# A change to a kernel

A Trainium2 kernel in raw Bass. Each change is traced through the code before it is run; then its result is given, and at the end why.

## The inputs

From the reference program:

~~~python
kernel_name = 'mk_adaln_attn_ffn_d1_seqx_r4_2db937'
~~~

The reference program's inputs, by name, type and shape:

~~~text
x: float32 [32, 64, 1024]
cond_128: float32 [32, 128]
fside_S_0: float32 [64]
L0_cond_W0: float32 [128, 128]
L0_cond_b0: float32 [128]
L0_cond_W1: float32 [128, 128]
L0_cond_b1: float32 [128]
L0_cond_W2: float32 [128, 8]
L0_cond_b2: float32 [8]
L0_cond_weight: float32 [8, 64, 64, 1]
L0_cond_bias_k: float32 [8, 64]
L0_attn_w_attn: float32 [3072, 1024]
L0_attn_w_proj: float32 [1024, 1024]
L0_attn_adapter_wte: float32 [10, 1024]
L0_attn_gating: float32 [1]
L0_cond2_weight: float32 [64, 16, 9]
L0_cond2_c_weight: float32 [64, 128]
L0_ffn_W_base: float32 [1024, 1024]
L0_ffn_b_base: float32 [1024]
L0_ffn_W_router: float32 [8, 1024]
L0_ffn_A: float32 [8, 16, 1024]
L0_ffn_B: float32 [8, 1024, 16]
~~~

## The kernel

This version passes the check below. Parts that the changes do not touch are left out, as marked.

~~~python
from contextlib import ExitStack
import numpy as np
import concourse.bass as bass
from concourse import mybir
F32 = mybir.dt.float32
F32R = mybir.dt.float32r
U32 = mybir.dt.uint32
ALU = mybir.AluOpType
ACT = mybir.ActivationFunctionType
AX = mybir.AxisListType.X
ds = bass.ds
P = 128
NB, NC, L = 32, 64, 1024
TOK = NB * NC
HD = 32
GH = P // HD
NG = L // P
UT = 512
NU = TOK // UT
UB = UT // NC
UP = UB // 2
KC = L // P
NP = NB // 2
NA = 10
NE, RANK = 8, 16
# ... lines 26 to 28 left out
KW = 2 * NC + 2 * NA
PH = 8
CONV = NC // CG
NF = L + NE * RANK + NE
HALF, KH = L // 2, KC // 2
NJ = NP // 2
NPROD = 7
A11, S1, A22, S2, A12, S4, S3, A21 = range(8)
WEIGHT_SLOT = (0, 3, 4, 5, 1, 2, 6)
B11, B21, B22, T1, T4, T2, T3 = range(NPROD)
NPREP, PREP = 16, HALF // 2
HIDDEN = NE * RANK + NE
# ... lines 41 to 44 left out
Q_, K_, V_ = 0, 1, 2
# ... lines 46 to 48 left out
def wait(eng, sem, value):
    if not isinstance(value, int) or value > 0:
        eng.wait_ge(sem, value)
def split_passes(hi_l, lo_l, hi_r, lo_r):
    return ((hi_l, hi_r), (hi_l, lo_r), (lo_l, hi_r))
class Space:
    def __init__(self, nc, prefix, at):
        self.nc, self.prefix, self.at = nc, prefix, at
# ... lines 57 to 63 left out
def mixing(nc, ctx, d, psum, z, z_f, z_raw, ctx_dram, aggb_dram, first_weights, places):
    wst, whi, wlo, whi_f, w_first, w_hi, w_lo = first_weights
    tiny_at, small_at, aggT_at, x_at, aggb_at = places
    bank = [psum[:, 512 * i:512 * (i + 1)] for i in range(8)]
    small_bank, turned_bank, agg_psum = bank[7], bank[3], bank[5:7]
    def sem(name):
        return ctx.enter_context(nc.semaphore(name))
    sb = Space(nc, "m", tiny_at).take
# ... lines 72 to 77 left out
    ident = sb("ident", [NB, NB])
# ... lines 79 to 83 left out
    sb = Space(nc, "m", small_at).take
# ... lines 85 to 92 left out
    NX = len(x_at)
# ... lines 94 to 117 left out
    x_in = [sem(f"m_x_in{j}") for j in range(NX)]
# ... lines 119 to 134 left out
        def load_x(sp, i):
            if i >= NX:
                sp.wait_ge(z_mm, i - NX + 1)
            sp.dma_start(xbuf[i % NX][:], d["x"][2 * i:2 * i + 2].rearrange("b c l -> (b c) l")).then_inc(x_in[i % NX], 16)
# ... lines 139 to 225 left out
    class Vector:
# ... lines 227 to 260 left out
        def weight_lo(dve, x):
            dve.wait_ge(w_hi[x], 1)
            dve.tensor_tensor(wlo[:, :, x, :], wst[:, :, x, :], whi_f[:, :, x, :], ALU.subtract).then_inc(w_lo[x], 1)
        def add(dve, i):
# ... lines 265 to 267 left out
            if i % 2 == 0:
                dve.tensor_tensor(raw_place(i), psum[:, 0:1024].rearrange("p (c t) -> p c t", t=P),
                                  bias.broadcast_to([P, KC, P]), ALU.add).then_inc(z_sum, 1)
            else:
                for half in range(2):
                    add = dve.tensor_tensor(raw_place(i)[:, 4 * half:4 * half + 4, :],
                                            slot_bank(i, half).rearrange("p (c t) -> p c t", t=P),
                                            bias.broadcast_to([P, 4, P]), ALU.add)
                add.then_inc(z_sum, 1)
        def low(dve, i):
            dve.wait_ge(z_hi, i + 1)
            dve.tensor_tensor(z_place(z, i, 1), raw_place(i), z_place(z_f, i, 0), ALU.subtract).then_inc(z_lo, 1)
# ... lines 280 to 286 stand in the diff
        def sem(name):
            return ctx.enter_context(nc.semaphore(name))
        Z = 2 * KC * UT * 4
        FORM = 2 * KH * HALF * 4
        def at(name, place, shape, dt=F32):
            return Space(nc, "f", place).take(name, shape, dt)
# ... lines 293 to 295 left out
        wform = [at(f"wform{i}", place, [P, 2, KH, HALF], F32R)
                 for i, place in enumerate([zbase + FORM * i for i in (0, 1, 2, 3, 6, 7)] + [wide_at])]
        PART = KH * P * 4
        act_hi = [at(f"act_hi{f}", acts_at + 2 * PART * f, [P, KH, P], F32R) for f in range(8)]
        act_lo = [at(f"act_lo{f}", acts_at + 2 * PART * f + PART, [P, KH, P], F32R) for f in range(8)]
        act_sum = [at(f"act_sum{f}", acts_at + 2 * PART * f + PART, [P, KH, P]) for f in range(8)]
        raw = at("raw", staged_at, [P, 2, KC, P])
        xt = [at("xt0", staged_at + 4 * PART, [P, L]), at("xt1", acts_at + 2 * PART * A21, [P, L])]
        s1 = at("s1", spare_at, [P, HALF])
# ... lines 305 to 308 left out
        prep_lo = at("prep_lo", staged_at, [P, NPROD, PREP], F32R)
        prep_hi = at("prep_hi", staged_at + NPROD * PREP * 4, [P, 5, PREP], F32R)
        adapters_at = zbase + NU * Z + 3 * KC * 3 * P * 4
# ... lines 312 to 314 left out
        prep_hi_two = adapters.take("prep_hi_two", [P, 2, PREP], F32R)
        both = Space(nc, "", adapters.at)
        ident = both.take("ident", [P, P])
# ... lines 318 to 322 left out
        sb = attn.take
# ... lines 324 to 351 left out
        pairs = Space(nc, "f", both.at)
        sb = pairs.take
        x1 = sb("x1", [P, 2, L])
        xn = sb("xn", [P, 2, L])
# ... lines 356 to 367 stand in the diff
        we = sb("we", [P, 2, 3, NE])
        hw = at("hw", staged_at + 4 * PART, [P, 2, P])
        hwThi = at("hwThi", staged_at + 4 * PART + 2 * P * 4, [P, 2, P], F32R)
        hwTlo = at("hwTlo", staged_at + 4 * PART + 4 * P * 4, [P, 2, P], F32R)
        assert attn.at <= nc.sbuf_usable_end and pairs.at <= nc.sbuf_usable_end
        bS, bY, bQ, bK, bV = bank[0:4], bank[4], bank[5], bank[6], bank[7]
        bAT, bPT, bAD = bS[0], bS[1:3], bS[3]
        SW = 2 * P
        score_slots = psum[:, 0:2 * UP * SW].rearrange("p (j c) -> p j c", c=SW)
        AKT, AVS = 2 * P, 3 * P
# ... lines 378 to 384 stand in the diff
        wte_lo = sem("a_wte_lo")
        mm_done = {Q_: sem("a_q_mm"), K_: sem("a_k_mm"), V_: sem("a_v_mm")}
# ... lines 387 to 391 left out
        v_tr = sem("a_v_tr")
# ... lines 393 to 409 left out
        aprobs = sem("a_aprobs")
# ... lines 411 to 422 left out
        y_copied = sem("a_y_copied")
# ... lines 424 to 426 left out
        edges = sem("f_edges")
        prep_in = sem("f_prep_in")
# ... lines 429 to 435 stand in the diff
        wh_lo = sem("f_wh_lo")
        lora_in = sem("f_lora_in")
# ... lines 438 to 442 left out
        x_in = [sem(f"f_x_in{t}") for t in range(2)]
# ... lines 444 to 446 left out
        prod = sem("f_prod")
        s1_set = sem("f_s1")
        v2_set = sem("f_v2")
        u22_set = sem("f_u22")
        u21_set = sem("f_u21")
        w12_set = sem("f_w12")
        row1_set = sem("f_row1")
# ... lines 454 to 464 stand in the diff
        hw_tr = sem("f_hw_tr")
        hwT_hi = sem("f_hwT_hi")
        hwT_set = sem("f_hwT_set")
        lora_mm = sem("f_lora_mm")
        stored = [sem(f"f_stored{t}") for t in range(2)]
# ... lines 470 to 487 left out
        def prep_at(n):
            g, u = n // NU, n % NU
            if n == NG * NU - 2:
                return NPREP - 1
            return 2 * g + u - 1 if n > 0 and u < 2 else None
        def prep_part(k):
            return k // 8, k % 8 // 2, k % 2
        def plain(f):
            t, half = {A11: (0, 0), A12: (0, 1), A21: (1, 0), A22: (1, 1)}[f]
            return raw[:, t, KH * half:KH * (half + 1), :]
        def ffn(G):
            return G >= NJ
# ... lines 500 to 509 left out
        def x_of(G, t):
            return xn[:, t, :] if ffn(G) else xt[t][:]
        @block.sync
        def _(sp):
            mix_sync.begin(sp)
            mix_sync.load_x(sp, 4)
            for dst, src in ((wte, "wteT"), (cosT, "cos"), (sinT, "sin"), (mask, "mask"), (ident, "ident"),
                             (gate, "gate"), (asel, "asel"), (amask, "amask"), (afold, "afold"), (alow, "alow")):
                sp.dma_start(dst[:], d[src]).then_inc(consts, 16)
# ... lines 519 to 521 left out
            sp.wait_ge(z_mm, NP)
            for dst, src in ((iota, "iota"), (bbase, "bbase"), (toep, "toep")):
                sp.dma_start(dst[:], d[src]).then_inc(fconsts, 16)
            def store_y(g, u):
                sp.wait_ge(y_copied, NU * g + u + 1)
                sp.dma_start(y_dram[u * UP:(u + 1) * UP, :, ds(g, 1), :].rearrange("i p a t -> p i (a t)"),
                             ysb[:].rearrange("p (i t) -> p i t", i=UP)).then_inc(y_out, 16)
            def load_prep(k, first_use):
                if first_use:
                    for x in (Q_, K_, V_):
                        sp.wait_ge(w_lo[x], k // 2 + 1 if k == 0 else (k + 1) // 2 + 1)
                gemm, c, h = prep_part(k)
                for r, (s0, s1, ds_) in enumerate(((B11, T1, 3), (B21, B22, 1))):
                    rows = (d["wprojT"][c + KH * r] if gemm == 0 else d["wffnT"][c + KH * r])[:, 0:L]
# ... lines 536 to 579 stand in the diff
            def unit_step(g, u):
                n = NU * g + u
                if n and prep_at(n - 1) is not None:
                    store_prep(prep_at(n - 1))
                if prep_at(n) is not None:
# ... lines 585 to 595 stand in the diff
                if t == 0:
                    sp.wait_ge(row1_set, 2 * G + 2)
                else:
                    sp.wait_ge(row2_set, G + 1)
# ... lines 600 to 608 stand in the diff
                wait(sp, conv_mm, 2 * (p - 1) if p >= 2 else 0)
                for f in range(PH):
                    q, u = (f - TAPS // 2) % PH, int(f < TAPS // 2)
                    sp.dma_start(x8[p % 2][CG * f:CG * (f + 1), :, u:u + L // PH],
                                 x1_dram[p].rearrange("(g c) (q m) -> c g q m", c=CG, q=PH)[:, :, q, :]
                                 ).then_inc(x8_in[p % 2], 16)
            def store_out(G, t):
                row_ready(G, t)
                p = 2 * (G - NJ) + t
# ... lines 618 to 626 stand in the diff
                    put_aside(G - 1, 0)
                    put_aside(G - 1, 1)
                load_y(G + 1)
                load_x(G + 1, 1)
# ... lines 631 to 640 stand in the diff
            def turn_group():
# ... lines 642 to 674 stand in the diff
            turn_group()
# ... lines 676 to 678 left out
            sp.wait_ge(y_out, 16 * NG * NU)
            for t in range(2):
                sp.wait_ge(stored[t], 16 * NJ)
        @block.gpsimd
        def _(pool):
# ... lines 684 to 687 left out
            pool.memset(aprob[:].bitcast(F32), 0.0).then_inc(cleared, 1)
# ... lines 689 to 706 stand in the diff
        def _(pe):
            mix_tensor.begin(pe)
            def attend_scores(m, groups):
# ... lines 710 to 716 left out
                for s in range(UP):
                    for b in range(2):
                        for t in range(2):
                            heads = slice(2 * HD * t, 2 * HD * (t + 1))
                            at = (s % 2) * SW
                            mm = pe.matmul(bS[2 * t + s // 2][NC * b:NC * b + NC, at:at + KW],
# ... lines 723 to 726 left out
            def attend_transposes(m):
                pe.wait_ge(aprobs, 2 * m + 2)
                for i in range(UP):
                    tr = pe.transpose(bAT[:, i * P:(i + 1) * P], aprob[:, i, :].bitcast(F32),
# ... lines 731 to 733 left out
                for t, dst in enumerate(bPT):
                    pe.wait_ge(probs, 2 * m + t + 1)
                    for j in range(4):
                        tr = pe.transpose(dst[:, j * P:(j + 1) * P],
                                          prob[t][:, 2 * j:2 * j + 2, :].rearrange("p h k -> p (h k)"), ident[:])
                    tr.then_inc(p_tr, 1)
            def attend_values(m, groups):
# ... lines 741 to 747 left out
                for s in range(UP):
                    for b in range(2):
                        for hp in range(2):
                            mm = pe.matmul(y[2 * HD * hp:2 * HD * (hp + 1), (2 * s + b) * NC:(2 * s + b + 1) * NC],
# ... lines 752 to 758 left out
            def project_chunk(x, dst, g, u, c):
# ... lines 760 to 763 left out
                for i, (w, zs) in enumerate(split_passes(whi, wlo, z[:, u, 0, c, :], z[:, u, 1, c, :])):
                    mm = pe.matmul(dst, w[:, c, x, :], zs,
# ... lines 766 to 776 left out
            def project_adapter(g, n):
# ... lines 778 to 780 left out
                for c in range(KC):
                    for i, w in enumerate((whi, wlo)):
                        mm = pe.matmul(bAD[:, 0:2 * P], wte2[:, c * 2 * NA:c * 2 * NA + P],
# ... lines 784 to 807 left out
            def product(G, i):
# ... lines 809 to 825 left out
                for c in range(KH):
                    for n, (a, w) in enumerate(split_passes(act_hi[i], act_lo[i], 0, 1)):
                        mm = pe.matmul(prod_bank[i][:], a[:, c, :], wform[i][:, w, c, :],
                                       start=(i < 4 and c == 0 and n == 0), stop=(c == KH - 1 and n == 2),
                                       skip_group_check=True)
                mm.then_inc(prod, 1)
            def convolve(p):
# ... lines 833 to 837 left out
                for b in range(2):
                    for g in range(CONV):
                        for j in range(2):
                            o = 512 * b + P * g
                            mm = pe.matmul(bConv[:, o:o + P], x8[p % 2][:, CONV * b + g, j:j + P], toep[:, g, j, :],
                                           start=(j == 0), stop=(j == 1))
                    mm.then_inc(conv_mm, 1)
            def hidden(G):
# ... lines 846 to 869 stand in the diff
                    mm = pe.matmul(dst[:], h[:, t, :], w[:, part, :], start=False, stop=True, skip_group_check=True)
                mm.then_inc(lora_mm, 1)
# ... lines 872 to 931 left out
        def _(act):
# ... lines 933 to 944 left out
            def split_hi(x, g, n):
# ... lines 946 to 949 left out
                act.activation(whi[:, :, x, :], wst[:, :, x, :], ACT.Copy).then_inc(w_hi[x], 1)
# ... lines 951 to 956 left out
            def attend_copies(m):
                act.wait_ge(a_tr, m + 1)
                wait(act, y_mm, m)
                act.activation(aT[:], bAT[:], ACT.Copy).then_inc(aT_copied, 1)
                for t, src in enumerate(bPT):
                    act.wait_ge(p_tr, 2 * m + t + 1)
                    act.activation(pT[t][:].rearrange("p s q -> p (s q)"), src[:], ACT.Copy).then_inc(pT_copied, 1)
            def y_copy(m):
                act.wait_ge(y_mm, m + 1)
                wait(act, y_out, 16 * m)
# ... lines 967 to 973 stand in the diff
                act.activation(prep_hi_two[:], prep_raw[:, 5:7, :], ACT.Copy).then_inc(prep_hi_set, 1)
            def high(G, f):
                if f == A21:
                    act.wait_ge(v2_set, NJ)
                    wait(act, hidden_mm, G - NJ)
                elif G:
                    act.wait_ge(prod, NPROD * (G - 1) + f + 1)
                if f in (S1, S2, S4, S3):
                    act.wait_ge(act_summed, 4 * G + 1 + (S1, S2, S4, S3).index(f))
                    src = act_sum[f][:]
                else:
                    if ffn(G):
                        act.wait_ge(conv_set, 4 * (G - NJ) + (2 if f in (A11, A12) else 4))
                    else:
                        act.wait_ge(y_in, 16 * (G + 1))
                    src = plain(f)
                act.activation(act_hi[f][:], src, ACT.Copy).then_inc(act_hi_set, 1)
            def first_share(G):
                act.wait_ge(prod, NPROD * G + 1)
                wait(act, v2_set, G)
                act.activation(s1[:], bA[:], ACT.Copy).then_inc(s1_set, 1)
# ... lines 995 to 1000 stand in the diff
                if att:
# ... lines 1002 to 1013 left out
                if u == 0:
                    act.wait_ge(akv_mm, g + 1)
                    wait(act, ak_tr, g)
                    act.activation(akv[:], bAD[0:2 * NA, 0:2 * P], ACT.Copy).then_inc(akv_copied, 1)
# ... lines 1018 to 1023 left out
                if u == 0:
                    act.wait_ge(ak_tr, g + 1)
                    wait(act, scores, 2 * n)
                    for h in range(GH):
                        at = 2 * NC + h % 2 * NA
# ... lines 1029 to 1064 left out
            next_forms(1)
            def group(G):
# ... lines 1067 to 1084 stand in the diff
                group(G)
        @block.vector
        def _(dve):
            mix_vector.begin(dve)
            mix_vector.add(dve, 0)
# ... lines 1090 to 1123 left out
            def attend_softmax(m):
# ... lines 1125 to 1153 left out
                dve.tensor_reduce(astat[:, 1, :], atmp[:], AX, ALU.add).then_inc(asum, 1)
# ... lines 1155 to 1163 left out
                flat = atmp[:].rearrange("p (t i h) a -> p t i (h a)", t=2, i=UP)
                dve.tensor_copy(parts[:, 0], flat).then_inc(aprob_hi, 1)
# ... lines 1166 to 1172 stand in the diff
                    wait(dve, prep_sum, done)
                    dve.tensor_tensor(part[:, dst, :], part[:, a, :], part[:, b, :], ALU.subtract).then_inc(prep_sum, 1)
                take(T3, B22, T1, 0)
# ... lines 1176 to 1181 stand in the diff
                    dve.wait_ge(prep_hi_set, 3 * k + n + 1)
                    dve.tensor_tensor(prep_lo[:, s0:s1_, :], prep_raw[:, s0:s1_, :], hi.bitcast(F32), ALU.subtract
                                      ).then_inc(prep_lo_set, 1)
            def add_up(G, f):
                if G:
                    dve.wait_ge(prod, NPROD * (G - 1) + f + 1)
# ... lines 1188 to 1191 left out
                if f == S1:
                    ins = dve.tensor_tensor(act_sum[S1][:], plain(A21), plain(A22), ALU.add)
                elif f == S2:
                    dve.wait_ge(act_summed, 4 * G + 1)
                    ins = dve.tensor_tensor(act_sum[S2][:], act_sum[S1][:], plain(A11), ALU.subtract)
                elif f == S4:
                    dve.wait_ge(act_summed, 4 * G + 2)
                    ins = dve.tensor_tensor(act_sum[S4][:], plain(A12), act_sum[S2][:], ALU.subtract)
                else:
                    ins = dve.tensor_tensor(act_sum[S3][:], plain(A11), plain(A21), ALU.subtract)
                ins.then_inc(act_summed, 1)
            def low(G, f):
                dve.wait_ge(act_hi_set, form_count(form_order, f, G))
                src = act_sum[f][:] if f in (S1, S2, S4, S3) else plain(f)
# ... lines 1206 to 1214 stand in the diff
                dve.wait_ge(v2_set, G + 1)
                dve.wait_ge(prod, NPROD * G + 2)
                dve.tensor_tensor(u2[:, 1, :], bC[:], u2[:, 1, :], ALU.add).then_inc(u22_set, 1)
            def share21(G):
                if ffn(G):
                    dve.wait_ge(lora_mm, 4 * (G - NJ) + 3)
                else:
                    dve.wait_ge(prod, NPROD * G + 3)
                dve.wait_ge(v2_set, G + 1)
                dve.tensor_tensor(u2[:, 0, :], bD[:], u2[:, 0, :], ALU.add).then_inc(u21_set, 1)
            def share12(G):
                dve.wait_ge(prod, NPROD * G + 4)
                dve.wait_ge(v2_set, G + 1)
# ... lines 1228 to 1241 stand in the diff
                                         other.rearrange("p (m q) -> p m q", q=PH), ALU.add)
            def out11(G):
                if ffn(G):
                    dve.wait_ge(lora_mm, 4 * (G - NJ) + 1)
                else:
                    dve.wait_ge(prod, NPROD * G + 5)
                out_half(G, 0, 0, bA, x_of(G, 0)[:, 0:HALF]).then_inc(row1_set, 1)
            def out12(G):
                if ffn(G):
                    dve.wait_ge(lora_mm, 4 * (G - NJ) + 2)
                else:
                    dve.wait_ge(prod, NPROD * G + 6)
                dve.wait_ge(w12_set, G + 1)
                out_half(G, 0, 1, bC, w12[:]).then_inc(row1_set, 1)
            def row2(G):
                dve.wait_ge(prod, NPROD * G + 7)
                dve.wait_ge(u21_set, G + 1)
                out_half(G, 1, 0, bB, u2[:, 0, :])
                out_half(G, 1, 1, bB, u2[:, 1, :]).then_inc(row2_set, 1)
            def convolved(p):
                t = p % 2
                dve.wait_ge(ctxb_in[t], 16 * (p // 2 + 1))
                for b in range(2):
                    dve.wait_ge(conv_mm, 2 * p + b + 1)
                    dve.tensor_tensor(
# ... lines 1267 to 1269 left out
                        .broadcast_to([P, CONV, PH, CG]), ALU.add).then_inc(conv_set, 1)
            def router(G):
                base = ROUTE_ALL * (G - NJ)
                count = [0]
                def done(ins):
                    ins.then_inc(route, 1)
                    count[0] += 1
# ... lines 1277 to 1292 stand in the diff
                then(dve.reciprocal(rs[:, :, 3:4], rs[:, :, 2:3]))
                then(dve.tensor_scalar(rs[:, :, 6:7], rs[:, :, 3:4], LORA_SCALE, None, ALU.mult))
                then(dve.tensor_tensor(rs[:, :, 7:8], rs[:, :, 1:2], rs[:, :, 6:7], ALU.mult))
                for t in range(2):
                    for k in range(2):
                        done(dve.tensor_scalar(we[:, t, k, :], iota[:], rs[:, t, 4 + k:5 + k], rs[:, t, 6 + k:7 + k],
                                               ALU.is_equal, ALU.mult))
                dve.wait_ge(route, base + count[0])
                then(dve.tensor_tensor(we[:, :, 2, :], we[:, :, 0, :], we[:, :, 1, :], ALU.add))
                assert count[0] == ROUTE_ALL
# ... lines 1303 to 1317 stand in the diff
                add_up(0, S4)
                add_up(0, S3)
                for f in (A11, S1, A22, A12):
                    low(0, f)
                dve.wait_ge(act_summed, 4)
                for f in (S2, S4):
                    low(0, f)
                low(0, S3)
            def unit_step(g, u):
                n = NU * g + u
                if n == 0:
# ... lines 1329 to 1331 left out
                    mix_vector.weight_lo(dve, V_)
                    mix_on(UP + 4, NP - 5)
                if n == 1:
# ... lines 1335 to 1340 stand in the diff
                rotate(Q_, bQ, qr, n, ((scores, 2 * n),), n)
                if n == 0:
                    mix_on(NP - 1, NP)
                if n == 1:
                    mix_vector.low(dve, NP - 1)
                    dve.memset(x8[0][0:P // 2, :, 0:1], 0.0).then_inc(edges, 1)
                    dve.memset(x8[0][P // 2:P, :, L // PH:L // PH + 1], 0.0).then_inc(edges, 1)
# ... lines 1348 to 1351 left out
                if u == 0:
# ... lines 1353 to 1356 left out
                    dve.tensor_scalar(avh[:], avs[:], alow[:, 0:1], None, ALU.mult).then_inc(avh_set, 1)
                    dve.wait_ge(avh_set, g + 1)
# ... lines 1359 to 1365 stand in the diff
                unit_step(n // NU, n % NU)
            attend_softmax(NG * NU - 1)
            def group(G):
# ... lines 1369 to 1417 left out
                if G == 1:
                    dve.wait_ge(y_copied, NG * NU)
                    dve.memset(x8[1][0:P // 2, :, 0:1], 0.0).then_inc(edges, 1)
                    dve.memset(x8[1][P // 2:P, :, L // PH:L // PH + 1], 0.0).then_inc(edges, 1)
                if G == 2:
                    dve.wait_ge(lora_in, 16)
# ... lines 1424 to 1442 stand in the diff
        zbase = -(-nc.sbuf_base // 32) * 32
        z = ctx.enter_context(nc.sbuf_tensor("z", [P, NU, 2, KC, UT], F32R))
        wst = ctx.enter_context(nc.sbuf_tensor("w_st", [P, KC, 3, P], F32))
        whi = ctx.enter_context(nc.sbuf_tensor("w_hi", [P, KC, 3, P], F32R))
        wlo = ctx.enter_context(nc.sbuf_tensor("w_lo", [P, KC, 3, P], F32R))
        w_in = ctx.enter_context(nc.semaphore("w_in"))
        w_first = {x: ctx.enter_context(nc.semaphore(f"w_first{x}")) for x in (Q_, K_, V_)}
# ... lines 1450 to 1456 stand in the diff
    cos = np.cos(angle).astype(np.float32).T
    sin = np.sin(angle).astype(np.float32).T
    q, k = np.arange(P)[:, None] % NC, np.arange(NC)[None, :]
    row, part = np.arange(P) % (GH * NA), np.arange(P) // (GH * NA)
    return {
        "asel": ((row[None, :] % NA == np.arange(2 * NA)[:, None] % NA) & (part < 3)[None, :]).astype(np.float32),
# ... lines 1463 to 1514 left out
~~~

## The check

Each version is built for the chip and then run in the instruction-level simulator with its race detector on. The run must end, and the outputs must be finite and agree with the reference within bounds. A version can fail by a data race, a semaphore race, a deadlock, NaN or inf, wrong values, a read of memory that it has not written, or a refusal by the build. The simulator fills memory that was never written with NaN and refuses most reads of bytes that still belong to an earlier tile.

## Change 1, to the kernel above

~~~diff
--- before.py
+++ after.py
@@ -280,7 +280,7 @@
     def clear(pool):
         pool.memset(aggT[:], 0.0).then_inc(cleared, 1)
     return (Sync, clear, Tensor, Scalar, Vector), ctx_out, z_mm, z_sum, z_lo
-def program(nc, d, psum, z, zbase, y_dram, x1_dram, xn_dram, w_forms, ctx_dram, aggb_dram, weights, out):
+def program(nc, d, psum, z, zbase, y_dram, x1_dram, w_forms, ctx_dram, aggb_dram, weights, out):
     wst, whi, wlo, whi_f, w_first, w_in, w_hi, w_lo = weights
     bank = [psum[:, 512 * i:512 * (i + 1)] for i in range(8)]
     with ExitStack() as ctx:
@@ -356,12 +356,11 @@
         loraB = sb("loraB", [P, 3, HALF])
         loraBlo = at("loraBlo", loraB.manual_sbuf_range[0], [P, 3, HALF], F32R)
         loraBhi = sb("loraBhi", [P, 3, HALF], F32R)
-        wh = sb("wh", [P, KC, HIDDEN])
-        whlo = at("whlo", wh.manual_sbuf_range[0], [P, KC, HIDDEN], F32R)
-        whhi = sb("whhi", [P, KC, HIDDEN], F32R)
+        wh = sb("wh", [P, KC, 2, HIDDEN])
+        wh_both = at("wh_both", wh.manual_sbuf_range[0], [P, KC, 2, HIDDEN], F32R)
         x8 = [x8, sb("x8_next", [P, 2 * CONV, L // PH + 1])]
         ctxb = [sb(f"ctxb{t}", [P, P]) for t in range(2)]
-        lg = sb("lg", [P, 2, NE])
+        hid = at("hid", adapters_at, [P, 2, HIDDEN])
         top = sb("top", [P, 2, 8])
         topi = sb("topi", [P, 2, 8], U32)
         rs = sb("rs", [P, 2, 8])
@@ -378,7 +377,9 @@
         AR = GH * NA
         bA, bC, bD, bB = bank[6], bank[5], bank[4], bank[7]
         prod_bank = (bA, bC, bD, bB, bA, bC, bB)
-        bConv, bH, bT = psum[:, 0:2 * 512], bank[2], bank[3]
+        bConv = psum[:, 0:2 * 512]
+        bHT = psum[:, 2 * 512:4 * 512].rearrange("p (t n) -> p t n", t=2)
+        HT = 512 - P
         consts = sem("a_consts")
         cleared = sem("a_cleared")
         wte_hi = sem("a_wte_hi")
@@ -429,7 +430,8 @@
         prep_sum = sem("f_prep_sum")
         prep_hi_set = sem("f_prep_hi")
         prep_lo_set = sem("f_prep_lo")
-        prep_out = sem("f_prep_out")
+        prep_lo_out = sem("f_prep_lo_out")
+        prep_hi_out = sem("f_prep_hi_out")
         wform_in = [sem(f"f_wform_in{i}") for i in range(NPROD)]
         wh_in = sem("f_wh_in")
         wh_hi = sem("f_wh_hi")
@@ -454,11 +456,12 @@
         row2_set = sem("f_row2")
         xn_set = sem("f_xn_set")
         x1_out = [sem(f"f_x1_out{t}") for t in range(2)]
-        xn_out = [sem(f"f_xn_out{t}") for t in range(2)]
         x8_in = [sem(f"f_x8_in{t}") for t in range(2)]
         conv_mm = sem("f_conv_mm")
         conv_set = sem("f_conv_set")
         hidden_mm = sem("f_hidden_mm")
+        hid_lo = sem("f_hid_lo")
+        hid_set = sem("f_hid_set")
         route = sem("f_route")
         route_exp = sem("f_route_exp")
         hw_set = sem("f_hw_set")
@@ -536,44 +539,46 @@
                     sp.dma_start(prep_raw[:, s0:s1 + 1:ds_, :],
                                  rows.rearrange("p (s n) -> p s n", s=2)[:, :, PREP * h:PREP * (h + 1)]).then_inc(prep_in, 16)
             def store_prep(k):
+                gemm, c, h = prep_part(k)
                 sp.wait_ge(prep_lo_set, 3 * (k + 1))
-                gemm, c, h = prep_part(k)
-                for part, s0, s1, src in ((0, 0, 5, prep_hi), (0, 5, 7, prep_hi_two), (1, 0, 7, prep_lo)):
+                for done, part, s0, s1, src in ((prep_lo_out, 1, 0, 7, prep_lo), (prep_hi_out, 0, 0, 5, prep_hi),
+                                                (prep_hi_out, 0, 5, 7, prep_hi_two)):
                     sp.dma_start(w_forms[gemm, s0:s1, :, part, c, PREP * h:PREP * (h + 1)].rearrange("s p n -> p s n"),
-                                 src[:].bitcast(F32)).then_inc(prep_out, 16)
-                sp.wait_ge(prep_out, 48 * (k + 1))
-            def load_form(gemm, i):
-                if gemm:
-                    sp.wait_ge(prod, NPROD * (NJ - 1) + i + 1)
-                sp.dma_start(wform[i][:].bitcast(F32), w_forms[gemm, WEIGHT_SLOT[i]]).then_inc(wform_in[i], 16)
+                                 src[:].bitcast(F32)).then_inc(done, 16)
+                sp.wait_ge(prep_lo_out, 16 * (k + 1))
+            def load_form(i):
+                sp.dma_start(wform[i][:].bitcast(F32), w_forms[0, WEIGHT_SLOT[i]]).then_inc(wform_in[i], 16)
             def load_y(G):
                 wait(sp, act_summed, 4 * G)
                 sp.wait_ge(y_out, 16 * (NU * (NG - 1) + G // 2 + 1))
                 sp.dma_start(raw[:], y_dram[2 * G:2 * G + 2].rearrange("i p k t -> p i k t")).then_inc(y_in, 16)
             def load_x(G, t):
+                p = 2 * (G % NJ) + t
                 if ffn(G):
-                    sp.wait_ge(xn_out[t], 16 * NJ)
+                    sp.wait_ge(x1_out[t], 16 * NJ)
+                    wait(sp, stored[t], 16 * (G - NJ))
+                    sp.dma_start(x1[:, t, :], x1_dram[p]).then_inc(x_in[t], 16)
+                    return
                 if t == 0:
                     wait(sp, row1_set, 2 * G - 1 if G else 0)
                 else:
                     wait(sp, v2_set, G)
-                p = 2 * (G % NJ) + t
-                rows = xn_dram[p] if ffn(G) else d["x"][2 * p:2 * p + 2].rearrange("b c l -> (b c) l")
-                sp.dma_start(x_of(G, t), rows).then_inc(x_in[t], 16)
+                sp.dma_start(xt[t][:], d["x"][2 * p:2 * p + 2].rearrange("b c l -> (b c) l")).then_inc(x_in[t], 16)
             def load_ctx(p):
                 wait(sp, conv_set, 2 * (p - 1) if p >= 2 else 0)
                 sp.dma_start(ctxb[p % 2][:], ctx_dram[:, p * P:(p + 1) * P].broadcast_to([P, P])).then_inc(ctxb_in[p % 2], 16)
             def early(u):
                 if u == 1:
                     sp.wait_ge(mm_done[V_], NU * (NG - 1) + 1)
-                    load_form(0, 0)
-                    load_form(0, 1)
+                    load_form(0)
+                    load_form(1)
                 if u == 2:
                     sp.wait_ge(mm_done[V_], NU * (NG - 1) + 2)
-                    load_form(0, 2)
-                    load_form(0, 3)
+                    load_form(2)
+                    load_form(3)
                 if u == NU - 1:
                     sp.wait_ge(mm_done[V_], NU * NG - 1)
+                    sp.wait_ge(prep_hi_out, 32 * NPREP)
                     load_y(0)
                     load_x(0, 0)
                     load_x(0, 1)
@@ -585,11 +590,16 @@
                     load_prep(prep_at(n), u == 0 or n == 1)
                 if last(g):
                     early(u)
+                if n == NG * NU - 1:
+                    sp.wait_ge(mm_done[V_], NU * NG)
+                    for i in range(4, NPROD):
+                        load_form(i)
                 if not first(g, u):
                     store_y(*((g, u - 1) if u else (g - 1, NU - 1)))
                 if u == 2 and not last(g):
                     for x in (Q_, K_, V_):
                         sp.wait_ge(w_lo[x], g + 1)
+                    sp.wait_ge(prep_hi_out, 32 * (prep_at(n - 1) + 1))
                     sp.dma_start(wst[:], d["wqkvT"][ds(g + 1, 1)].rearrange("a p k x c -> p (a k) x c")
                                  ).then_inc(w_in, 16)
             def row_ready(G, t):
@@ -600,9 +610,6 @@
             def put_aside(G, t):
                 row_ready(G, t)
                 sp.dma_start(x1_dram[2 * G + t], x1[:, t, :]).then_inc(x1_out[t], 16)
-            def keep(G, t):
-                sp.wait_ge(xn_set, 2 * G + t + 1)
-                sp.dma_start(xn_dram[2 * G + t], xn[:, t, :]).then_inc(xn_out[t], 16)
             def spread(p):
                 load_ctx(p)
                 sp.wait_ge(x1_out[p % 2], 16 * (p // 2 + 1))
@@ -618,9 +625,6 @@
                 sp.dma_start(out[2 * p:2 * p + 2].rearrange("b c l -> (b c) l"), x1[:, t, :]).then_inc(stored[t], 16)
             for n in range(NG * NU):
                 unit_step(n // NU, n % NU)
-            sp.wait_ge(mm_done[V_], NU * NG)
-            for i in range(4, NPROD):
-                load_form(0, i)
             store_y(NG - 1, NU - 1)
             def proj_group(G):
                 if G >= 1:
@@ -631,10 +635,7 @@
                 if G == 0:
                     sp.wait_ge(y_out, 16 * NG * NU)
                     sp.dma_start(loraB[:, 0:2, :], d["loraB"].rearrange("p (s n) -> p s n", s=2)).then_inc(lora_in, 16)
-                    sp.dma_start(wh[:], d["wffnT"][:, :, L:NF].rearrange("q p n -> p q n")).then_inc(wh_in, 16)
-                if G >= 1:
-                    keep(G - 1, 0)
-                    keep(G - 1, 1)
+                    sp.dma_start(wh[:, :, 1, :], d["wffnT"][:, :, L:NF].rearrange("q p n -> p q n")).then_inc(wh_in, 16)
                 if G in (1, 2):
                     spread(G - 1)
                 load_x(G + 1, 0)
@@ -642,33 +643,20 @@
                 G = NJ - 1
                 put_aside(G - 1, 0)
                 put_aside(G - 1, 1)
-                load_form(1, 0)
-                keep(G - 1, 0)
-                load_form(1, 1)
-                keep(G - 1, 1)
-                load_form(1, 2)
-                load_form(1, 3)
                 spread(2)
-                load_form(1, 4)
                 spread(3)
-                load_form(1, 5)
                 put_aside(G, 0)
-                load_form(1, 6)
+                load_x(G + 1, 0)
                 put_aside(G, 1)
-                keep(G, 0)
-                load_x(G + 1, 0)
-                keep(G, 1)
                 load_x(G + 1, 1)
             def ffn_group(G):
                 if G > NJ:
+                    load_x(G, 0)
                     store_out(G - 1, 1)
-                if G < 2 * NJ - 1:
-                    load_x(G + 1, 1)
+                    load_x(G, 1)
                 if G < 2 * NJ - 2:
                     spread(2 * (G - NJ + 2))
                     spread(2 * (G - NJ + 2) + 1)
-                if G < 2 * NJ - 1:
-                    load_x(G + 1, 0)
                 store_out(G, 0)
             for G in range(NJ - 1):
                 proj_group(G)
@@ -689,18 +677,16 @@
             pool.wait_ge(z_mm, NP)
             pool.memset(vbd[:], 0.0).then_inc(cleared, 1)
             def add_bias(G, t):
-                if t == 0:
-                    pool.wait_ge(row1_set, 2 * G + 2)
-                else:
-                    pool.wait_ge(row2_set, G + 1)
-                wait(pool, xn_out[t], 16 * G)
+                pool.wait_ge(x_in[t], 16 * (G + 1))
+                if G > NJ and t == 0:
+                    pool.wait_ge(row1_set, 2 * G - 1)
+                if G > NJ and t == 1:
+                    pool.wait_ge(v2_set, G)
                 pool.tensor_tensor(xn[:, t, :].rearrange("p (m q) -> p q m", q=PH),
                                    x1[:, t, :].rearrange("p (q m) -> p q m", q=PH),
                                    bbase[:].rearrange("p (m q) -> p q m", q=PH), ALU.add).then_inc(xn_set, 1)
             pool.wait_ge(fconsts, 16 * NFCONST)
-            pool.wait_ge(v_tr, NG * NU)
-            pool.wait_ge(aprobs, 2 * NG * NU)
-            for G in range(NJ):
+            for G in range(NJ, 2 * NJ):
                 for t in range(2):
                     add_bias(G, t)
         @block.tensor
@@ -846,24 +832,24 @@
                 j = G - NJ
                 if j == 0:
                     pe.wait_ge(wh_lo, 1)
-                wait(pe, hw_set, j)
+                    pe.wait_ge(y_copied, NG * NU)
+                wait(pe, hid_set, j)
+                wait(pe, hwT_set, j)
                 for t, halves in enumerate(((A11, A12), (A21, A22))):
                     for half, f in enumerate(halves):
                         pe.wait_ge(act_set, form_count(low_order, f, G))
                         for c in range(KH):
-                            for n, (a, w) in enumerate(split_passes(act_hi[f], act_lo[f], whhi, whlo)):
-                                mm = pe.matmul(bH[:, HIDDEN * t:HIDDEN * (t + 1)], a[:, c, :], w[:, KH * half + c, :],
-                                               start=(half == 0 and c == 0 and n == 0),
-                                               stop=(half == 1 and c == KH - 1 and n == 2))
+                            w = wh_both[:, KH * half + c, :, :]
+                            pe.matmul(bHT[:, t, 0:2 * HIDDEN], act_hi[f][:, c, :], w.rearrange("p s n -> p (s n)"),
+                                      start=(half == 0 and c == 0), stop=False, skip_group_check=True)
+                            mm = pe.matmul(bHT[:, t, 0:HIDDEN], act_lo[f][:, c, :], w[:, 0, :],
+                                           start=False, stop=(half == 1 and c == KH - 1), skip_group_check=True)
                 mm.then_inc(hidden_mm, 1)
             def turn_hidden(G):
                 j = G - NJ
-                if j == 0:
-                    pe.wait_ge(y_copied, NG * NU)
                 pe.wait_ge(hw_set, j + 1)
-                wait(pe, hwT_set, j)
                 for t in range(2):
-                    tr = pe.transpose(bT[:, P * t:P * (t + 1)], hw[:, t, :], ident[:])
+                    tr = pe.transpose(bHT[:, t, HT:512], hw[:, t, :], ident[:])
                 tr.then_inc(hw_tr, 1)
             def low_rank(G, dst, t, part):
                 for h, w in split_passes(hwThi, hwTlo, loraBhi, loraBlo):
@@ -967,7 +953,7 @@
                 act.activation(ysb[:], y_bank(m)[:], ACT.Copy).then_inc(y_copied, 1)
             def prep_high(k):
                 act.wait_ge(prep_in, 32 * (k + 1))
-                wait(act, prep_out, 48 * k)
+                wait(act, prep_hi_out, 32 * k)
                 act.activation(prep_hi[:, 0:3, :], prep_raw[:, 0:3, :], ACT.Copy).then_inc(prep_hi_set, 1)
                 act.wait_ge(prep_sum, 4 * (k + 1))
                 act.activation(prep_hi[:, 3:5, :], prep_raw[:, 3:5, :], ACT.Copy).then_inc(prep_hi_set, 1)
@@ -995,6 +981,15 @@
             def next_forms(G):
                 for f in form_order(G)[:-1]:
                     high(G, f)
+                    if G == NJ and f == A12:
+                        load_form(4)
+                    if G == NJ and f == A21:
+                        load_form(5)
+                    if G == NJ and f == S4:
+                        load_form(6)
+            def load_form(i):
+                act.wait_ge(prod, NPROD * (NJ - 1) + i + 1)
+                act.dma_start(wform[i][:].bitcast(F32), w_forms[1, WEIGHT_SLOT[i]]).then_inc(wform_in[i], 16)
             def unit_step(g, u):
                 n = NU * g + u
                 att = not first(g, u)
@@ -1067,18 +1062,24 @@
                 j = G - NJ
                 high(G, S3)
                 if ffn(G):
+                    act.wait_ge(hidden_mm, j + 1)
+                    wait(act, hw_set, j)
+                    act.activation(hid[:], bHT[:, :, HIDDEN:2 * HIDDEN], ACT.Copy).then_inc(hid_lo, 1)
                     act.wait_ge(route, ROUTE_EXP + ROUTE_ALL * j)
                     act.activation(rs[:, :, 1:2], rs[:, :, 0:1], ACT.Exp).then_inc(route_exp, 1)
                 first_share(G)
                 if ffn(G):
                     act.wait_ge(hw_tr, j + 1)
                     wait(act, lora_mm, 4 * j)
-                    act.activation(hwThi[:].rearrange("p t k -> p (t k)"), bT[:, 0:2 * P], ACT.Copy).then_inc(hwT_hi, 1)
+                    act.activation(hwThi[:], bHT[:, :, HT:512], ACT.Copy).then_inc(hwT_hi, 1)
+                if G == NJ - 1:
+                    for i in range(4):
+                        load_form(i)
                 if G < 2 * NJ - 1:
                     next_forms(G + 1)
                 if G == 2:
                     act.wait_ge(wh_in, 16)
-                    act.activation(whhi[:], wh[:], ACT.Copy).then_inc(wh_hi, 1)
+                    act.activation(wh_both[:, :, 0, :], wh[:, :, 1, :], ACT.Copy).then_inc(wh_hi, 1)
                     act.wait_ge(lora_diff, 1)
                     act.activation(loraBhi[:], loraB[:], ACT.Copy).then_inc(lora_hi, 1)
             for G in range(1, 2 * NJ):
@@ -1166,7 +1167,7 @@
                 dve.wait_ge(aprob_hi, m + 1)
                 dve.tensor_tensor(parts[:, 1], flat, parts[:, 0].bitcast(F32), ALU.subtract).then_inc(aprobs, 1)
                 dve.tensor_copy(parts[:, 2], parts[:, 0].bitcast(F32)).then_inc(aprobs, 1)
-            def prep(k):
+            def prep_sums(k):
                 dve.wait_ge(prep_in, 32 * (k + 1))
                 part = prep_raw
                 def take(dst, a, b, done):
@@ -1176,6 +1177,7 @@
                 take(T1, T1, B11, 0)
                 take(T2, B22, T1, 4 * k + 2)
                 take(T4, B21, T2, 4 * k + 3)
+            def prep_low(k):
                 for n, (s0, s1_, hi) in enumerate(((0, 3, prep_hi[:, 0:3, :]), (3, 5, prep_hi[:, 3:5, :]),
                                                    (5, 7, prep_hi_two[:]))):
                     dve.wait_ge(prep_sum, 4 * (k + 1))
@@ -1206,9 +1208,15 @@
                 dve.tensor_tensor(act_lo[f][:], src, act_hi[f][:].bitcast(F32), ALU.subtract).then_inc(act_set, 1)
             def shares(G):
                 dve.wait_ge(s1_set, G + 1)
-                dve.wait_ge(x_in[0], 16 * (G + 1))
+                if ffn(G):
+                    dve.wait_ge(xn_set, 2 * (G - NJ) + 1)
+                else:
+                    dve.wait_ge(x_in[0], 16 * (G + 1))
                 dve.tensor_tensor(w12[:], s1[:], x_of(G, 0)[:, HALF:L], ALU.add)
-                dve.wait_ge(x_in[1], 16 * (G + 1))
+                if ffn(G):
+                    dve.wait_ge(xn_set, 2 * (G - NJ) + 2)
+                else:
+                    dve.wait_ge(x_in[1], 16 * (G + 1))
                 dve.tensor_tensor(u2[:], x_of(G, 1).rearrange("p (s n) -> p s n", s=2),
                                   s1[:].rearrange("p (s n) -> p s n", s=1).broadcast_to([P, 2, HALF]), ALU.add
                                   ).then_inc(v2_set, 1)
@@ -1228,14 +1236,9 @@
                 dve.tensor_tensor(w12[:], bB[:], w12[:], ALU.add).then_inc(w12_set, 1)
             def out_half(G, t, half, src, other):
                 if ffn(G):
-                    if G == NJ:
-                        dve.wait_ge(x1_out[t], 16 * NJ)
-                        dve.wait_ge(xn_set, 2 * (NJ - 1) + t + 1)
-                    wait(dve, stored[t], 16 * (G - NJ))
+                    dve.wait_ge(xn_set, 2 * (G - NJ) + t + 1)
                     return dve.tensor_tensor(x1[:, t, HALF * half:HALF * (half + 1)], src[:], other, ALU.add)
-                if G:
-                    dve.wait_ge(x1_out[t], 16 * G)
-                    dve.wait_ge(xn_set, 2 * (G - 1) + t + 1)
+                wait(dve, x1_out[t], 16 * G)
                 span = slice(P // 2 * half, P // 2 * (half + 1))
                 return dve.tensor_tensor(x1[:, t, :].rearrange("p (q m) -> p m q", q=PH)[:, span, :],
                                          src.rearrange("p (m q) -> p m q", q=PH),
@@ -1277,16 +1280,15 @@
                 def then(ins):
                     done(ins)
                     dve.wait_ge(route, base + count[0])
-                both_h = bH[:, 0:2 * HIDDEN].rearrange("p (t n) -> p t n", t=2)
-                logits = both_h[:, :, NE * RANK:HIDDEN]
-                dve.wait_ge(hidden_mm, G - NJ + 1)
-                done(dve.tensor_copy(lg[:], logits))
-                done(dve.max(top[:, 0, :], bH[:, NE * RANK:HIDDEN]))
-                then(dve.max(top[:, 1, :], bH[:, HIDDEN + NE * RANK:2 * HIDDEN]))
+                dve.wait_ge(hid_lo, G - NJ + 1)
+                dve.tensor_tensor(hid[:], bHT[:, :, 0:HIDDEN], hid[:], ALU.add).then_inc(hid_set, 1)
+                dve.wait_ge(hid_set, G - NJ + 1)
+                done(dve.max(top[:, 0, :], hid[:, 0, NE * RANK:HIDDEN]))
+                then(dve.max(top[:, 1, :], hid[:, 1, NE * RANK:HIDDEN]))
                 done(dve.tensor_tensor(rs[:, :, 0:1], top[:, :, 1:2], top[:, :, 0:1], ALU.subtract))
                 assert count[0] == ROUTE_EXP
-                done(dve.max_index(topi[:, 0, :], top[:, 0, :], lg[:, 0, :]))
-                then(dve.max_index(topi[:, 1, :], top[:, 1, :], lg[:, 1, :]))
+                done(dve.max_index(topi[:, 0, :], top[:, 0, :], hid[:, 0, NE * RANK:HIDDEN]))
+                then(dve.max_index(topi[:, 1, :], top[:, 1, :], hid[:, 1, NE * RANK:HIDDEN]))
                 then(dve.tensor_copy(rs[:, :, 4:6], topi[:, :, 0:2]))
                 dve.wait_ge(route_exp, G - NJ + 1)
                 then(dve.tensor_scalar(rs[:, :, 2:3], rs[:, :, 1:2], 1.0, None, ALU.add))
@@ -1303,15 +1305,14 @@
                 wait(dve, hw_tr, G - NJ)
                 for t in range(2):
                     ins = dve.tensor_tensor(hw[:, t, :].rearrange("p (e r) -> p e r", r=RANK),
-                                            bH[:, HIDDEN * t:HIDDEN * t + P].rearrange("p (e r) -> p e r", r=RANK),
+                                            hid[:, t, 0:P].rearrange("p (e r) -> p e r", r=RANK),
                                             we[:, t, 2, :].rearrange("p (e a) -> p e a", a=1).broadcast_to([P, NE, RANK]),
                                             ALU.mult)
                 ins.then_inc(hw_set, 1)
             def split_hidden(G):
                 dve.wait_ge(hwT_hi, G - NJ + 1)
                 wait(dve, lora_mm, 4 * (G - NJ))
-                dve.tensor_tensor(hwTlo[:].rearrange("p t k -> p (t k)"), bT[:, 0:2 * P],
-                                  hwThi[:].rearrange("p t k -> p (t k)").bitcast(F32), ALU.subtract).then_inc(hwT_set, 1)
+                dve.tensor_tensor(hwTlo[:], bHT[:, :, HT:512], hwThi[:].bitcast(F32), ALU.subtract).then_inc(hwT_set, 1)
             def first_forms():
                 add_up(0, S1)
                 add_up(0, S2)
@@ -1335,6 +1336,8 @@
                     dve.wait_ge(cleared, NCLEAR - 1)
                 if not first(g, u):
                     attend_softmax(n - 1)
+                if prep_at(n) is not None:
+                    prep_sums(prep_at(n))
                 rotate(K_, bK, kr, n, ((kbd_set, n),), n)
                 if n == 0:
                     mix_on(NP - 5, NP - 1)
@@ -1359,7 +1362,7 @@
                     wait(dve, y_mm, n)
                     dve.tensor_tensor(avbd[:], avs[:], avh[:].bitcast(F32), ALU.subtract).then_inc(avbd_set, 1)
                 if prep_at(n) is not None:
-                    prep(prep_at(n))
+                    prep_low(prep_at(n))
                 if n == NG * NU - 1:
                     first_forms()
             for n in range(NG * NU):
@@ -1424,19 +1427,18 @@
                     dve.tensor_tensor(loraB[:, 2, :], loraB[:, 0, :], loraB[:, 1, :], ALU.subtract).then_inc(lora_diff, 1)
                 if G == 3:
                     dve.wait_ge(wh_hi, 1)
-                    dve.tensor_tensor(whlo[:], wh[:], whhi[:].bitcast(F32), ALU.subtract).then_inc(wh_lo, 1)
+                    dve.tensor_tensor(wh_both[:, :, 1, :], wh[:, :, 1, :], wh_both[:, :, 0, :].bitcast(F32), ALU.subtract).then_inc(wh_lo, 1)
                     dve.wait_ge(lora_diff, 1)
                     dve.wait_ge(lora_hi, 1)
                     dve.tensor_tensor(loraBlo[:], loraB[:], loraBhi[:].bitcast(F32), ALU.subtract).then_inc(lora_lo, 1)
             for G in range(2 * NJ):
                 group(G)
-ROUTE_EXP, ROUTE_ALL = 4, 16
+ROUTE_EXP, ROUTE_ALL = 3, 15
 def build(nc, d, out):
     y_dram = nc.dram_tensor("y_scratch", (NP, P, NG, P), F32).ap()
     ctx_dram = nc.dram_tensor("ctx_scratch", (1, TOK), F32).ap()
     aggb_dram = nc.dram_tensor("aggb_scratch", (1, TOK), F32).ap()
     x1_dram = nc.dram_tensor("x1_scratch", (NP, P, L), F32).ap()
-    xn_dram = nc.dram_tensor("xn_scratch", (NP, P, L), F32).ap()
     w_forms = nc.dram_tensor("w_forms", (2, NPROD, P, 2, KH, HALF), F32).ap()
     with ExitStack() as ctx:
         psum = ctx.enter_context(nc.psum_tensor("psum", [P, 8 * 512], F32))
@@ -1450,7 +1452,7 @@
         w_his = {x: ctx.enter_context(nc.semaphore(f"w_hi_set{x}")) for x in (Q_, K_, V_)}
         w_los = {x: ctx.enter_context(nc.semaphore(f"w_lo_set{x}")) for x in (Q_, K_, V_)}
         weights = (wst, whi, wlo, whi[:, :, :, :].bitcast(F32), w_first, w_in, w_his, w_los)
-        program(nc, d, psum, z, zbase, y_dram, x1_dram, xn_dram, w_forms, ctx_dram, aggb_dram, weights, out)
+        program(nc, d, psum, z, zbase, y_dram, x1_dram, w_forms, ctx_dram, aggb_dram, weights, out)
 def constants():
     theta = (1.0 / 10000.0 ** (np.arange(0, HD, 2, dtype=np.float32) / HD)).astype(np.float32)
     angle = np.outer(np.arange(NC, dtype=np.float32), theta).astype(np.float32)
~~~

### Trace

**Step 1. Hunks in order.**
- `program` and `build` lose `xn_dram`.
- `wh`/`whhi` become one `[P, KC, 2, HIDDEN]` buffer viewed as `wh_both`. `lg` goes. `hid` sits at `adapters_at`.
- `bHT` spans banks 2 and 3, and `HT = 384`.
- `prep_out` splits into `prep_lo_out` and `prep_hi_out`. `xn_out` goes; `hid_lo` and `hid_set` come.
- Sync: `store_prep` waits only on the low store, `load_form` serves gemm 0 only, the ffn `load_x` fills `x1` from `x1_dram`, `keep` goes, and forms 4 to 6 load at n=31.
- Pool: `add_bias` moves to G=8..15.
- PE: `hidden` issues a 272-column and a 136-column matmul; the transposes go to columns 384..511.
- Act: reloads the gemm 1 forms and copies into `hid`.
- DVE: `prep` splits in two, `shares`/`out_half` wait on `xn_set`, the router reads `hid`, and the route constants become 3 and 15.

**Step 2. Prep stores.** Can `prep_low(k)` overwrite `prep_lo` while store k-1 reads it? Sync executes `sp.wait_ge(prep_lo_out, 16 * (k + 1))` in `store_prep(k)`, and only then `load_prep(k+1)`. DVE waits `prep_in, 32 * (k + 1)`, which orders the two. For `prep_hi` and `prep_hi_two`, Act waits `prep_hi_out, 32 * k`, two stores of 16 each. Stores of k follow `prep_lo_set`, so they cannot fill that count early.

**Step 3. Regions reused after prep.** PREP=256, so `prep_lo` takes 7168 bytes and `prep_hi` 5120, ending at 12288 of `staged_at`. `raw` takes 8192 and `xt0` 4096, the same range. `prep_at(30)=15`. At n=31 sync stores part 15 and then runs `early(3)`, whose `prep_hi_out, 32 * NPREP` = 512 guards `load_y(0)` and `load_x`. At u=2 of g=6, `prep_at(25)=12`; the wait for 416 covers parts 0..12 before `wst` is filled.

**Step 4. DRAM forms.** Does `load_form(0)` at n=29 read unfinished stores? Gemm 0 is parts 0..7, and both the 416 wait and the per-part low waits stand before it. Gemm 1 on Act comes after `y_in`, issued behind the 512 wait, so it is ordered too.

**Step 5. Earlier `prep_sums`.** At n=29 DVE waits for part 14 before `rotate(K_)`. Sync needs `store_prep(13)`, fed by DVE unit 28, and `y_copied` 28, fed by earlier softmax. No edge returns to DVE unit 29. At u=0 `load_prep` also needs all three `w_lo` at g+1. The DVE lines that raise them after group 0 are left out, so a cycle there can be neither shown nor excluded.

**Step 6. Forms 4 to 6 at n=31.** FORM is 16384 and slots 6 and 7 are z of u=3. `mm_done[V_], NU * NG` = 32 stands before the loads. Sync now blocks there before `store_y(30)`. Act's `y_copy(30)` needs `y_out` for 30 stores, issued through unit 30, so V of unit 31 does not need the delayed store. `wide_at` is left out; the same `mm_done` wait guards it as before.

**Step 7. Gemm 1 forms on Act.** In group 7, after `first_share`, Act waits for prod 50..53. All activation forms of G=7 were issued through `high(G, S3)`, and `s1_set` is signalled, so PE needs no later Act form. Form 4 waits for prod 54, which `high(8, A12)` itself required (A12=4). Form 5 waits for 55, needing DVE shares. Form 6 waits for 56, needing S3, already supplied. Each `wform_in[i]` has one load in flight, since prod proves the earlier load was consumed.

**Step 8. `x1` and `xn` in ffn.** For G=8, `load_x` waits `x1_out[t], 128`, so the eight saves are complete. Pool waits `x_in[t], 144`, the ninth load. The removed `v_tr` and `aprobs` waits are reached through `x1_out`, the row outputs and PE products, all later than attention.

For G=9, `load_x(9,0)` waits stored 16 from the store issued at the end of `ffn_group(8)`. `store_out(8,1)` precedes `load_x(9,1)`. For G=15 stored must be 112, seven stores. Pool overwrites `xn[0]` after `row1_set` 2G-1: 17 at G=9, which is `out11(8)`; it overwrites `xn[1]` after `v2_set` 9. DVE's `out_half` waits `xn_set, 2 * (G - NJ) + t + 1`, so `x1` is not overwritten during Pool's read.

**Step 9. New deadlock question.** `shares(9)` now needs `xn_set` 4, hence `stored[1]`, hence `row2(8)`. If DVE ran `row2(8)` after `shares(9)` the chain would close. The group order is left out, yet `shares` overwrites `u2[:]` that `row2` reads, and `w12` that `out12` reads. A correct earlier kernel must have `row2(8)` first. No cycle follows from the printed lines.

**Step 10. Hidden product.** HIDDEN = 8*16+8 = 136. Columns 0..271 are below 384 and each t owns one bank. The first start clears its bank; hi×hi and lo×hi accumulate in 0..135, hi×lo in 136..271. Their sum is the old three-pass result. The Trainium skill's PSUM page says a start clears bits of the whole bank, so a transpose there could disturb an open group. `turn_hidden` waits `hw_set`, after the group was read, and the next group begins with its own start.

**Step 11. Bank collisions in 2 and 3.** Act reads low columns, then `hid_lo`; DVE adds, then `hid_set`; PE transposes after `hw_set`; Act reads after `hw_tr`; DVE after `hwT_hi`; PE's next `hidden` waits `hid_set` and `hwT_set`. The chain is serial. The first use waits `y_copied, 32`. `hwT_set, j` needs `turn_hidden(G-1)` ahead on PE; `out11(G-1)` needs `lora_mm`, and the next product into bA needs `out11`, consistent with that order.

**Step 12. `hid`.** It takes 1088 bytes. `prep_hi_two` alone is 2048 before `both`, so `hid` cannot reach `ident`. Its stores ended before `load_y(0)`. Act rewrites it after `hw_set, j`, following every router read. The add has one PSUM and one SBUF input, which is legal.

**Step 13. Router counts.** Two max, one difference: 3. Two indices, one copy, add, reciprocal, two scalings: 10. Four `we`, one sum: 15. These match the constants and the assertions.

**Step 14. `wh_both`.** The raw weights load into half 1, Act writes half 0, and DVE subtracts in place in half 1 after `wh_hi`. PE waits `wh_lo`. The size equals the old two buffers, and the rearranged 272 columns are contiguous.

**Step 15. Weighing.** No printed line gives a fault. The riskiest new access is the `x1` reload while Pool reads and DVE rewrites it, closed by the `stored`, `x_in` and `xn_set` waits. Residual risk lies in the left-out order of DVE `w_lo` and PE groups. The forecast is a pass.

Verdict before the run: it passes the check (chance of passing: 80 in 100).

### Result

The version passed the check. It also gave the right result on a Trainium2 chip.

## Why change 1 passed

A near version read memory that it had not written, or went out of bounds:

~~~text
RuntimeError: Attempt to read data for sbuf tensor f_wh_131 (id: 92) accessed memory that's potentially conflicting with
  - f_wh_both_132 (line 58, 
~~~

From that version to this one:

~~~diff
--- before.py
+++ after.py
@@ -1428,5 +1428,5 @@
                 if G == 3:
                     dve.wait_ge(wh_hi, 1)
-                    dve.tensor_tensor(wh_both[:, :, 1, :], wh[:, :, 1, :], wh[:, :, 0, :], ALU.subtract).then_inc(wh_lo, 1)
+                    dve.tensor_tensor(wh_both[:, :, 1, :], wh[:, :, 1, :], wh_both[:, :, 0, :].bitcast(F32), ALU.subtract).then_inc(wh_lo, 1)
                     dve.wait_ge(lora_diff, 1)
                     dve.wait_ge(lora_hi, 1)
~~~

The tightest place is the weight pair sharing bytes under two names. `wh_both` is laid at `wh.manual_sbuf_range[0]`. The load writes half 1 as `wh[:, :, 1, :]`. The Scalar engine then writes half 0 as `wh_both[:, :, 0, :]` and raises `wh_hi`. After `dve.wait_ge(wh_hi, 1)` the Vector engine reads `wh[:, :, 1, :]` and `wh_both[:, :, 0, :].bitcast(F32)`, each under the name that wrote it. It then writes half 1 as `wh_both`, and PE reads only `wh_both` after `wh_lo`.

The near version differs in one operand, `wh[:, :, 0, :]`. That half was never written as `wh`; its bytes belonged to `wh_both`. The message says so: a read of `f_wh_131` conflicts with `f_wh_both_132`. The rule that a read must use the owning name comes from the stated check and this message, not from a skill page. The address and values would be the same, so the near version would likely compute correctly on a chip (not run).

The values also hold: half 1 becomes weight minus high part, and each hidden bank gets high×high, low×high and high×low, the last added in by way of `hid`.

In the kernel before the change, `wh` and `whhi` were separate buffers and the subtraction read each under its own name.

The trace in hindsight. The forecast was right. Step 14 covers the deciding place: half 1 loaded, half 0 written by Act, the subtraction after `wh_hi`. It checks order, size and contiguity, but not under which name each half is read, which is where the near version broke. Step 15 named the `x1` reload as riskiest instead; its waits hold as stated in step 8. Recounted and correct: 12288 bytes, 416 and 512, prod 50 to 56, `x_in` 144, 272 and 136 columns, route counts 3, 10 and 15. Steps 5, 9 and 11 rested on left-out orders on the Vector engine and PE, and step 6 on the unprinted `wide_at`. The pass settles the doubt about a cycle through `w_lo` or `shares` for this build.

To carry over. When two separate buffers are merged into halves of one range under two names, list for each half the name of its last writer and check that every read, the in-place subtraction included, uses that name.
